# A change to a kernel

A Trainium2 kernel in raw Bass. Each change is traced through the code before it is run; then its result is given, and at the end why.

## The inputs

The reference program's inputs, by name, type and shape:

~~~text
L0_attn_embeddings: float32 [8, 256, 128]
L0_attn_Wq: float32 [16, 128, 8]
L0_attn_bq: float32 [16, 8]
L0_attn_Wk: float32 [16, 128, 8]
L0_attn_bk: float32 [16, 8]
L0_attn_Wv: float32 [16, 128, 8]
L0_attn_bv: float32 [16, 8]
L0_attn_Wo: float32 [128, 128]
L0_attn_bo: float32 [128]
L0_ffn_Wr: float32 [8, 128]
L0_ffn_br: float32 [8]
L0_ffn_W1: float32 [8, 512, 128]
L0_ffn_b1: float32 [8, 512]
L0_ffn_W2: float32 [8, 128, 512]
L0_ffn_b2: float32 [8, 128]
L0_ffn_gamma: float32 [128]
L0_ffn_beta: float32 [128]
L1_attn_miu_x: float32 [1, 1, 128]
L1_attn_lambda_: float32 [5, 1, 1, 128]
L1_attn_A_lora: float32 [128, 160]
L1_attn_B_lora: float32 [5, 32, 128]
L1_attn_td_miu: float32 [1, 1, 128]
L1_attn_td_A: float32 [128, 64]
L1_attn_td_B: float32 [64, 128]
L1_attn_u: float32 [2, 64]
L1_attn_Wr: float32 [128, 128]
L1_attn_Wk: float32 [128, 128]
L1_attn_Wv: float32 [128, 128]
L1_attn_Wg: float32 [128, 128]
L1_attn_Wo: float32 [128, 128]
L1_attn_gn_gamma: float32 [128]
L1_attn_gn_beta: float32 [128]
L1_ffn_theta: float32 [128, 128]
L1_ffn_phi: float32 [128, 128]
L1_ffn_theta_noise: float32 [128, 128]
L1_ffn_phi_noise: float32 [128, 128]
L2_attn_ln_gamma: float32 [128]
L2_attn_ln_beta: float32 [128]
L2_attn_w_qkv: float32 [128, 384]
L2_attn_b_qkv: float32 [384]
L2_attn_w_out: float32 [128, 128]
L2_attn_b_out: float32 [128]
L2_ffn_Wqkv: float32 [6, 128, 3072]
L2_ffn_q_scale: float32 [6, 64]
L2_ffn_k_scale: float32 [6, 64]
L2_ffn_Wo: float32 [6, 1024, 128]
L2_ffn_ln_g: float32 [6, 128]
L2_ffn_ln_b: float32 [6, 128]
L2_ffn_W1: float32 [6, 128, 682]
L2_ffn_b1: float32 [6, 682]
L2_ffn_W2: float32 [6, 341, 128]
L2_ffn_b2: float32 [6, 128]
L3_attn_Wqkv: float32 [128, 384]
L3_attn_Wout: float32 [128, 128]
L3_attn_bout: float32 [128]
L3_ffn_gate_kernel: float32 [128, 8]
L3_ffn_w0_kernel: float32 [8, 128, 256]
L3_ffn_w1_kernel: float32 [8, 128, 256]
L3_ffn_wo_kernel: float32 [8, 256, 128]
~~~

## The kernel

This version passes the check below. Parts that the changes do not touch are left out, as marked.

~~~python
from contextlib import ExitStack
import numpy as np
import concourse.bass as bass
from concourse import mybir
ALU = mybir.AluOpType
ACT = mybir.ActivationFunctionType
AX = mybir.AxisListType
F32 = mybir.dt.float32
BF16 = mybir.dt.bfloat16
U32 = mybir.dt.uint32
P = 128
D = 128
B, SEQ = 8, 256
TILES = B * SEQ // P
HALVES = SEQ // P
HEADS, DK = 16, 8
# ... lines 17 to 19 left out
class Signals:
    def __init__(self, nc, ctx, stage, seeded=False, **per):
        names = list(per) + ["apart"] * ("apart" not in per)
        self.sems = {name: ctx.enter_context(nc.semaphore(stage + "_" + name)) for name in names}
        self.per = per
        self.base = {name: int(seeded) for name in per}
    def __getitem__(self, name):
        return self.sems[name]
    def __call__(self, name, step, k=0):
        return self.sems[name], step * self.per[name] + (self.base[name] + k)
    def use(self, per):
        assert set(per) <= set(self.sems)
        self.per = per
# ... lines 33 to 40 left out
    def ended(self, steps, names=None):
        for name in names or self.per:
            self.base[name] += self.per[name] * steps
class Chain:
    def __init__(self, eng, signals, name, step):
        self.eng, self.signals, self.name, self.step, self.n = eng, signals, name, step, 0
# ... lines 47 to 54 left out
    def done(self):
        assert self.n == self.signals.per[self.name], (self.name, self.n)
# ... lines 57 to 66 left out
NORM_SIGNALS = dict(norm_chain=1, moments=1, var=1, rstd=1, xn=1, xT_psum=1, xT=1)
class Norm:
    def __init__(self, chip, ctx, tiles, turned=True):
        self.tiles = tiles
        sb = lambda name, shape: ctx.enter_context(chip.nc.sbuf_tensor(chip.tag + "norm_" + name, shape, F32))
# ... lines 72 to 80 left out
def norm_vector(nc, dve, sig, m, step, source, target, used, which="", settled=()):
    T = m.tiles
# ... lines 83 to 100 left out
def norm_rstd(nc, pool, sig, chip, m, step, which=""):
    pool.wait_ge(*sig("var" + which, step, 1))
    nc.gpsimd.tensor_tensor(m.rstd[:, :], m.var[:, :], chip.minus_half[:, :].to_broadcast([P, m.tiles]), ALU.pow)\
# ... lines 104 to 119 left out
TWO_PI_2 = float(np.float32(np.round((TWO_PI - TWO_PI_1) * 2 ** 20) / 2 ** 20))
# ... lines 121 to 126 left out
        sb = lambda name, shape: ctx.enter_context(nc.sbuf_tensor("angle_" + name, shape, F32))
        parts, angle, turns = sb("parts", [P, 4, D]), sb("sum", [P, 2, D]), sb("turns", [P, 2, D])
        sig = chip.once
        sig.use(dict(loaded=64, chain=10, reduced=1, set=2, entered=16 * (L1_GROUPS + 1)))
# ... lines 131 to 170 left out
def stage_l1_ffn(chip, cossin):
    nc, sig = chip.nc, chip.loop
    sig.use(L1_FFN_SIGNALS)
    T = TILES // L1_GROUPS
    with ExitStack() as ctx:
        sb = lambda name, shape: ctx.enter_context(nc.sbuf_tensor(chip.tag + name, shape, F32))
# ... lines 177 to 246 left out
        def _(pool):
            for step in range(L1_GROUPS):
                pool.wait_ge(*sig("var", step, 1))
                nc.gpsimd.tensor_tensor(norm.rstd[:, of(step)], norm.var[:, of(step)], chip.minus_half[:, :].to_broadcast([P, T]), ALU.pow)\
# ... lines 251 to 274 left out
EXPERTS = 8
TOKEN_TILES = 4
LOADS = 4
def moe_signals(gated, chunks):
    per = dict(NORM_SIGNALS, logits=1, routed=1, top=1, gap=1, exp_gap=1, h_psum=EXPERTS * chunks,
               hidden=EXPERTS * chunks, o_psum=EXPERTS, mixed=EXPERTS, x=1 if gated else 2, route_chain=10)
    if gated:
        per.update(silu=EXPERTS * chunks)
    else:
        per.update(rwT_psum=1, rwT=1, bias_psum=1, based=1, moments2=1, var2=1, rstd2=1, out_chain=3)
    return per
def stage_moe(chip, level):
    nc, T = chip.nc, TOKEN_TILES
    sig, loaded = chip.loop, chip.once
# ... lines 289 to 296 left out
    with ExitStack() as ctx:
        sb = lambda name, shape, dt=F32: ctx.enter_context(nc.sbuf_tensor(chip.tag + name, shape, dt))
        ps = lambda name, shape: ctx.enter_context(nc.psum_tensor(chip.tag + name, shape, F32))
# ... lines 300 to 306 left out
        if not gated:
            b_gate, b_up, b_down = sb("b_gate", [P, EXPERTS]), sb("b_up", [P, EXPERTS, chunks]), sb("b_down", [EXPERTS, D])
            gamma, beta = sb("gamma", [P, D]), sb("beta", [P, D])
# ... lines 310 to 330 left out
        def _(sp):
            names = [("w_gate", w_gate), ("iota", iota)]
            if not gated:
                names += [("b_gate", b_gate), ("b_up", b_up), ("b_down", b_down), ("gamma", gamma), ("beta", beta)]
# ... lines 335 to 458 left out
        def _(pool):
            def deviation(step):
                pool.wait_ge(*sig("var", step, 1))
                nc.gpsimd.tensor_tensor(norm.rstd[:, of(step)], norm.var[:, of(step)], chip.minus_half[:, :].to_broadcast([P, T]), ALU.pow)\
                  .then_inc(sig["rstd"], 1)
            def second_deviation(step):
                pool.wait_ge(*sig("var2", step, 1))
                nc.gpsimd.tensor_tensor(rstd2[:, :], var2[:, :], chip.minus_half[:, :].to_broadcast([P, T]), ALU.pow)\
# ... lines 467 to 473 left out
        def _(dve):
            def statistics(step):
                first = of(step).start
                for t in range(T):
                    ins = nc.vector.bn_stats(norm.stats[:, first + t, :], x_of(step)[:, t, :])
                ins.then_inc(sig["norm_chain"], 1)
                sig.apart(dve, "norm_chain", step, 1)
                for t in range(T):
                    ins = nc.vector.bn_aggr(norm.moments[:, first + t, :], norm.stats[:, first + t, :])
# ... lines 483 to 485 left out
            def normalize(step):
# ... lines 487 to 491 left out
                first = of(step).start
                for t in range(T):
                    ins = nc.vector.tensor_scalar(xn[:, step % 2, t, :], x_of(step)[:, t, :], norm.moments[:, first + t, 0:1],
                                                  norm.rstd[:, first + t:first + t + 1], ALU.subtract, ALU.mult)
                ins.then_inc(sig["xn"], 1)
            def choose(step):
# ... lines 498 to 501 left out
                else:
                    ins = nc.vector.tensor_tensor(logits[:, :, :], lg, b_gate[:, :].rearrange("p (a e) -> p a e", a=1).to_broadcast([P, T, EXPERTS]), ALU.add)
# ... lines 504 to 514 left out
            def route(step, chain):
# ... lines 516 to 523 left out
                ids = iota[:, :].rearrange("p (a e) -> p a e", a=1).to_broadcast(every)
                chain(nc.vector.tensor_tensor(to, ids, indexf[:, :, 0:1].to_broadcast(every), ALU.is_equal))
                chain(nc.vector.tensor_tensor(pick[:, :, :], ids, indexf[:, :, 1:2].to_broadcast(every), ALU.is_equal))
                chain(nc.vector.tensor_tensor(to, to, weights[:, :, 0:1].to_broadcast(every), ALU.mult))
                chain(nc.vector.tensor_tensor(pick[:, :, :], pick[:, :, :], weights[:, :, 1:2].to_broadcast(every), ALU.mult))
# ... lines 529 to 569 left out
            def finish_mix(step, out):
# ... lines 571 to 575 left out
                out(nc.vector.tensor_tensor(mix, mix, gamma[:, :].rearrange("p (a d) -> p a d", a=1).to_broadcast(row), ALU.mult))
                nc.vector.tensor_tensor(mix, mix, beta[:, :].rearrange("p (a d) -> p a d", a=1).to_broadcast(row), ALU.add).then_inc(sig["x"], 1)
# ... lines 578 to 631 left out
def joined(a, prefix, parts):
    columns = []
    for name, width in parts:
        v = a.pop(prefix + name) if prefix + name in a else a[name]
        v = np.asarray(v, np.float32).reshape(v.shape[0], width)
        columns.append(np.concatenate([v, np.zeros((P - v.shape[0], width), np.float32)]))
    return np.concatenate(columns, axis=1)
GROUPS, BAND = 4, 32
PAIRS = HEADS // 2
ROOM = 3
# ... lines 642 to 653 stand in the diff
        per.update(heads=2, negmax=GROUPS, negmaxT=1, q_aug=2)
    if level == 2:
        per.update(norm_chain_a=1, moments_a=1, var_a=1, rstd_a=1, xn_a=1, residual=1)
    return per
def stage_attention(chip, level):
    nc, sig, once = chip.nc, chip.loop, chip.once
    causal, softmax = level != 2, level != 3
    cut = causal and softmax
    scale = float(DK) ** -0.5
    dram = chip.dram
    T = HALVES
# ... lines 665 to 670 stand in the diff
        pack = sb("pack", [P, sum(width for _, width in ATTN_PARTS[level])])
# ... lines 672 to 679 stand in the diff
        if level == 2:
            chip.tag, tag = chip.tag + "second_", chip.tag
            second_norm = Norm(chip, ctx, 2 * T, turned=False)
            chip.tag = tag
            x1 = sb("x1", [P, T, D])
        xn, xT = sb("xn", [P, T, D]), sb("xT", [P, SEQ])
        if softmax:
            q_heads, k_heads, q_aug = (sb(name, [P, ROOM, GROUPS, SEQ]) for name in ("q_heads", "k_heads", "q_aug"))
        else:
            flat, k_heads, turned = sb("flat", [P, ROOM, 4, SEQ]), sb("k_heads", [P, ROOM, 2, GROUPS, SEQ]), sb("turned", [P, 2, 2, SEQ])
        v = sb("v", [P, ROOM, T, HEADS, BAND])
# ... lines 691 to 696 stand in the diff
        duo = ps("duo", [P, 2, T * SEQ])
        pvT = ps("pvT", [P, 2, SEQ])
        turn = ps("turn", [P, 4 * P])
        tokens2 = lambda bank: bank[:, 0:SEQ].rearrange("p (t d) -> p t d", t=T)
        kinds2 = lambda bank: bank.rearrange("p (n s) -> p n s", n=2)
        runs = lambda step: 0 <= step < B
# ... lines 703 to 706 left out
        def _(sp):
            sp.dma_start(pack[:, :], dram[f"A{level}_pack"]).then_inc(once["loaded"], 16)
            sp.dma_start(masks[:, :], dram["masks"]).then_inc(once["loaded"], 16)
        @block.tensor
        def _(pe):
            def turn_free(*before):
                for name, step, count in before:
                    if runs(step) and name in sig.per:
                        pe.wait_ge(*sig(name, step, count))
                        return
            def duo_free(*before):
                for name, step, count in before:
                    if runs(step) and name in sig.per:
# ... lines 720 to 726 left out
            def project(step):
# ... lines 728 to 730 left out
                for n, w in enumerate([wq, wk] if softmax else [wq, wk, tiles["wq_swap"], tiles["wk_swap"]]):
                    ins = nc.tensor.matmul(duo[:, n // 2, (n % 2) * SEQ:(n % 2 + 1) * SEQ], w[:, :], xT[:, :], start=True, stop=True)
# ... lines 733 to 740 left out
            def first_score(step, g):
# ... lines 742 to 746 left out
                if cut:
                    for j in range(GROUPS):
                        nc.tensor.matmul(kinds2(quad[:, j, :])[:, :, 0:P], ident_bf[:, :],
                                         mask[:, :].rearrange("p (o s) -> p o s", o=1).to_broadcast([P, T, P]),
                                         start=True, stop=False, skip_group_check=True)
                for t in range(T):
                    for j in range(GROUPS):
                        band = slice(BAND * j, BAND * (j + 1))
                        if softmax:
                            query, key = q_heads[band, step % ROOM, g, :], k_heads[band, step % ROOM, g, :]
                        else:
                            query, key = flat[band, step % ROOM, 0, :], k_heads[band, step % ROOM, 0, g, :]
                        if cut:
                            ins = nc.tensor.matmul(quad[:, j, t * P:(2 * t + 1) * P], query[:, t * P:(t + 1) * P],
                                                   key[:, 0:(t + 1) * P], start=False, stop=True, skip_group_check=True)
                        else:
                            ins = nc.tensor.matmul(quad[:, j, t * SEQ:(t + 1) * SEQ], query[:, t * P:(t + 1) * P], key,
                                                   start=True, stop=True, skip_group_check=True)
# ... lines 765 to 769 left out
                for t in range(T):
                    ins = nc.tensor.transpose(turn[:, t * P:(t + 1) * P], negmax[:, t, :], chip.ident[:, :])
                ins.then_inc(sig["negmaxT"], 1)
            def score(step, n):
                if softmax and n % 4 == 0:
                    pe.wait_ge(*sig("q_aug", step, n // 4 + 1))
# ... lines 776 to 786 stand in the diff
                        if softmax:
                            query, key = q_aug[band, step % ROOM, g, :], k_heads[band, step % ROOM, g, :]
                        else:
# ... lines 790 to 796 stand in the diff
                    pe.wait_ge(*once("set", 1))
                if g == 0:
                    pe.wait_ge(*sig("v", step, 1))
# ... lines 800 to 806 stand in the diff
                        ins = nc.tensor.matmul(pvT[BAND * j:BAND * (j + 1), g % 2, first:SEQ], v[:, step % ROOM, t, GROUPS * g + j, :],
                                               probs[:, GROUPS * g + j, t * SEQ:(t + 1) * SEQ - first], start=t == 0, stop=t == T - 1,
                                               skip_group_check=True)
                ins.then_inc(sig["pvT"], 1)
            def turn_weighed(step, half):
                pe.wait_ge(*sig("ctxr", step, half + 1))
# ... lines 813 to 828 left out
            def body(s):
# ... lines 830 to 834 left out
                if runs(s - 1):
                    duo_free(("probs", s - 1, 1))
# ... lines 837 to 842 left out
                if runs(s - 1):
                    duo_free(("probs", s - 1, 2))
# ... lines 845 to 848 left out
                if runs(s - 1):
                    duo_free(("probs", s - 1, 3))
                    score(s - 1, 3)
                if runs(s + 1):
                    duo_free(("probs", s - 1, 4), ("probs", s - 1, 3), ("probs", s - 1, 2), ("probs", s - 1, 1), ("probs", s - 2, 8), ("probs", s - 2, 7), ("probs", s - 2, 6), ("probs", s - 2, 5), ("rope", s, 1), ("heads", s, 2), ("probs", s - 2, 4), ("probs", s - 2, 3), ("probs", s - 2, 2), ("probs", s - 2, 1), ("probs", s - 3, 8), ("probs", s - 3, 7), ("probs", s - 3, 6), ("probs", s - 3, 5))
# ... lines 854 to 864 left out
                if runs(s - 1):
                    duo_free(("rope", s + 1, 1), ("heads", s + 1, 2), ("probs", s - 1, 4))
# ... lines 867 to 869 left out
                if runs(s - 1):
                    duo_free(("probs", s - 1, 5))
# ... lines 872 to 877 left out
                if runs(s - 1):
                    duo_free(("probs", s - 1, 6))
# ... lines 880 to 885 left out
                if runs(s - 1):
                    duo_free(("probs", s - 1, 7))
# ... lines 888 to 890 left out
                if runs(s):
                    duo_free(("probs", s - 1, 8), ("probs", s - 1, 7), ("probs", s - 1, 6), ("probs", s - 1, 5), ("rope", s + 1, 1), ("heads", s + 1, 2))
# ... lines 893 to 896 left out
        def _(act):
            def copy_xT(step):
# ... lines 899 to 903 left out
                if level == 2:
                    ins = nc.scalar.activation(xT[:, :], turn[:, 0:SEQ], ACT.Identity, bias=tiles["beta"][:, 0:1],
                                               scale=tiles["gamma"][:, 0:1])
# ... lines 907 to 909 left out
            def read_projection(step, half):
# ... lines 911 to 914 left out
                if softmax:
                    for g in (2 * half, 2 * half + 1):
                        for n, (to, bias) in enumerate(((q_heads, tiles["bq"]), (k_heads, tiles["bk"]))):
                            ins = nc.scalar.activation(to[:, step % ROOM, g, :], duo[:, 0, n * SEQ:(n + 1) * SEQ], ACT.Identity,
                                                       bias=bias[:, g:g + 1], scale=heads_of[:, g:g + 1])
                    ins.then_inc(sig["heads"], 1)
                else:
                    nc.scalar.activation(flat[:, step % ROOM, 0:2, :], kinds2(duo[:, 0, :]), ACT.Copy).then_inc(sig["flat"], 1)
# ... lines 923 to 928 left out
            def exponential(step, n):
# ... lines 930 to 932 left out
                to = probs[:, 2 * n:2 * n + 2, :]
                nc.scalar.activation(to, duo[:, :, 0:T * SEQ - (P if causal else 0)], ACT.Exp, scale=scale).then_inc(sig["probs"], 1)
# ... lines 935 to 983 left out
        def _(pool):
            def power(m, step, which):
                pool.wait_ge(*sig("var" + which, step, 1))
                nc.gpsimd.tensor_tensor(m.rstd[:, of(step)], m.var[:, of(step)], chip.minus_half[:, :].to_broadcast([P, T]), ALU.pow)\
# ... lines 988 to 992 left out
            def add_bias(step):
# ... lines 994 to 1000 left out
                nc.gpsimd.tensor_tensor(xs, xs, bo[:, :].rearrange("p (a d) -> p a d", a=1).to_broadcast([P, T, D]), ALU.add)\
                  .then_inc(sig["based"], 1)
            def only_heads(step, kind):
                pool.wait_ge(*(sig("rope", step, 1) if kind else sig("flat", step, 1)))
                if step >= ROOM:
                    pool.wait_ge(*(sig("scores", step - ROOM + 1) if kind else sig("first_scores", step - ROOM + 1)))
                keys = flat[:, step % ROOM, 2 * kind + 1:2 * kind + 2, :].to_broadcast([P, GROUPS, SEQ])
                of_group = heads_of[:, :].rearrange("p (g o) -> p g o", o=1).to_broadcast([P, GROUPS, SEQ])
# ... lines 1009 to 1029 left out
        def _(dve):
            def statistics(m, source, step, which):
                if step > 1:
                    dve.wait_ge(*sig("rstd" + which, step - 1))
                first = of(step).start
                for t in range(T):
                    ins = nc.vector.bn_stats(m.stats[:, first + t, :], source[:, t, :])
                ins.then_inc(sig["norm_chain" + which], 1)
                sig.apart(dve, "norm_chain" + which, step, 1)
                for t in range(T):
                    ins = nc.vector.bn_aggr(m.moments[:, first + t, :], m.stats[:, first + t, :])
# ... lines 1041 to 1043 left out
            def normalize(m, source, target, step, which):
                dve.wait_ge(*sig("rstd" + which, step, 1))
                first = of(step).start
                for t in range(T):
                    ins = nc.vector.tensor_scalar(target[:, t, :], source[:, t, :], m.moments[:, first + t, 0:1],
                                                  m.rstd[:, first + t:first + t + 1], ALU.subtract, ALU.mult)
# ... lines 1050 to 1065 left out
            def copy_v(step):
# ... lines 1067 to 1070 left out
                if step >= ROOM:
                    dve.wait_ge(*sig("pvT", step - ROOM + 1))
                vh = turn[:, 0:SEQ].rearrange("p (t h c) -> p t h c", t=T, c=DK)
                if softmax:
                    bias = tiles["bv"][:, :].rearrange("p (o h c) -> p o h c", o=1, c=DK).to_broadcast([P, T, HEADS, DK])
                    ins = nc.vector.tensor_tensor(v[:, step % ROOM, :, :, 0:DK], vh, bias, ALU.add)
# ... lines 1077 to 1082 stand in the diff
                cos, sin = (tiles["rope"][:, n:n + 1, :].to_broadcast([P, 2, SEQ]) for n in range(2))
                dve.wait_ge(*sig("proj", step, 1))
                dve.wait_ge(*sig("rope", step))
                nc.vector.tensor_tensor(turned[:, 1], kinds2(duo[:, 1, :]), sin, ALU.mult).then_inc(sig["rope_chain"], 1)
                dve.wait_ge(*sig("flat", step, 1))
                nc.vector.tensor_tensor(turned[:, 0], kinds2(duo[:, 0, :]), cos, ALU.mult).then_inc(sig["rope_chain"], 1)
                dve.wait_ge(*sig("rope_chain", step, 2))
                nc.vector.tensor_tensor(flat[:, step % ROOM, 2:4, :], turned[:, 0], turned[:, 1], ALU.add).then_inc(sig["rope"], 1)
            def reduce(step, g):
                if softmax:
# ... lines 1093 to 1097 left out
                    if causal:
# ... lines 1099 to 1119 left out
            def divide(step, half):
# ... lines 1121 to 1131 left out
                for t in range(T):
                    ins = nc.vector.tensor_tensor(context[:, t, 2 * half:2 * half + 2, :, :], weighed[:, 2 * t:2 * t + 2, :, 0:DK],
                                                  to[:, 2 * t:2 * t + 2].to_broadcast([P, 2, GROUPS, DK]), ALU.mult)
                ins.then_inc(sig["context"], 1)
            def add_output(step):
                dve.wait_ge(*sig("out_psum", step, 1))
                dve.wait_ge(*sig("based", step, 1))
                xs = x_of(step)
                nc.vector.tensor_tensor(xs, tokens2(turn), xs, ALU.add).then_inc(sig["x"], 1)
            def body(s):
                if runs(s + 3):
# ... lines 1143 to 1148 stand in the diff
                    add_output(s - 3)
                if softmax and runs(s - 1):
# ... lines 1151 to 1174 stand in the diff
    sig.ended(B)
    once.ended(1)
RW_HEADS, HS = 2, 64
LORA_R, TD_R = 32, 64
MIXES = 5
LANES = P // LORA_R
KEYS = 32
INNER_LEVELS, OUTER_LEVELS = 6, 3
# ... lines 1183 to 1189 left out
RW_PARTS = [("miu_x", 1), ("lambda", MIXES), ("td_miu", 1), ("u", 1), ("gamma", 1), ("beta", 1), ("A", MIXES * LORA_R),
            ("B4", LANES * D), ("B5", D), ("td_A", TD_R), ("td_B", D), ("wr", D), ("wk", D), ("wv", D), ("wg", D), ("wo", D),
            ("level_masks", INNER_LEVELS * KEYS)]
def stage_rwkv(chip):
    nc, dram, sig, once = chip.nc, chip.dram, chip.loop, chip.once
    sig.use(RW_SIGNALS)
    once.use(dict(loaded=16, set=1))
    T = HALVES
    with ExitStack() as ctx:
        sb = lambda name, shape, dt=F32: ctx.enter_context(nc.sbuf_tensor(chip.tag + name, shape, dt))
        ps = lambda name, shape: ctx.enter_context(nc.psum_tensor(chip.tag + name, shape, F32))
        pack = sb("pack", [P, sum(width for _, width in RW_PARTS)])
        tiles = views(pack, RW_PARTS)
# ... lines 1203 to 1221 left out
        runs = lambda step: 0 <= step < B
# ... lines 1223 to 1231 left out
        def _(pe):
# ... lines 1233 to 1255 left out
            def project_lora(step):
# ... lines 1257 to 1260 left out
                for f in range(MIXES):
                    at = f % LANES * LORA_R
                    ins = nc.tensor.matmul(turn[at:at + LORA_R, f // LANES, :], tiles["A"][:, f * LORA_R:(f + 1) * LORA_R], xm[:, :],
                                           start=True, stop=True, skip_group_check=True)
# ... lines 1265 to 1292 left out
            def level(step, n):
# ... lines 1294 to 1304 left out
                for b in range(SEQ // KEYS if n < INNER_LEVELS else SEQ // (2 * half)):
                    first = KEYS * b if n < INNER_LEVELS else 2 * half * b
                    other = first if n < INNER_LEVELS else first + half
                    row, t = first % P, first // P
                    for h in range(RW_HEADS):
# ... lines 1310 to 1316 left out
                        ins = nc.tensor.matmul(to, keys[head(h), first:first + half], queries[head(h), other:other + half],
                                               start=True, stop=True, skip_group_check=True)
                ins.then_inc(sig["levels" if n < INNER_LEVELS else "outer_levels"], 1)
            def weigh(step):
# ... lines 1321 to 1327 left out
                for h in range(RW_HEADS):
                    by, vh = weights[:, step % 2, h, :, :], v[:, step % MORE, :, head(h)]
                    to = [y[:, t * P + HS * h:t * P + HS * (h + 1)] for t in range(T)]
                    nc.tensor.matmul(to[0], by[:, 0, :], vh[:, 0, :], start=True, stop=True, skip_group_check=True)
                    nc.tensor.matmul(to[1], by[:, 2, :], vh[:, 0, :], start=True, stop=False, skip_group_check=True)
                    ins = nc.tensor.matmul(to[1], by[:, 1, :], vh[:, 1, :], start=False, stop=True, skip_group_check=True)
# ... lines 1334 to 1399 left out
        def _(act):
# ... lines 1401 to 1465 left out
            def scale_y(step):
                act.wait_ge(*sig("ynT_psum", step, 1))
                act.wait_ge(*sig("gated", step))
                nc.scalar.activation(ynT[:, :], turn[:, 0, :], ACT.Identity, bias=tiles["beta"][:, 0:1],
                                     scale=tiles["gamma"][:, 0:1]).then_inc(sig["ynT"], 1)
# ... lines 1471 to 1494 left out
        def _(pool):
            def deviation(step):
# ... lines 1497 to 1499 left out
                nc.gpsimd.tensor_tensor(norm.rstd[:, of(step)], norm.var[:, of(step)], chip.minus_half[:, :].to_broadcast([P, T]), ALU.pow)\
                  .then_inc(sig["rstd"], 1)
            def add_xT(step):
# ... lines 1503 to 1505 left out
                nc.gpsimd.tensor_tensor(mixd[:, step % 2, :, :], mixd[:, step % 2, :, :],
                                        xT[:, step % MORE:step % MORE + 1, :].to_broadcast([P, MIXES, SEQ]), ALU.add).then_inc(sig["mixed"], 1)
# ... lines 1508 to 1514 left out
            def update_k(step, n):
# ... lines 1516 to 1523 left out
                nc.gpsimd.tensor_tensor(mine, mine, other.to_broadcast([P, SEQ >> n, 1 << (n - 1)]), ALU.mult)\
                  .then_inc(sig["k_update" if n < INNER_LEVELS else "k_outer"], 1)
            def y_deviation(step):
# ... lines 1527 to 1529 left out
                nc.gpsimd.tensor_tensor(y_rstd[:, step % 2, :], y_var[:, step % 2, :],
                                        chip.minus_half[:, :].to_broadcast([P, T * RW_HEADS]), ALU.pow).then_inc(sig["y_rstd"], 1)
# ... lines 1532 to 1558 left out
        def _(dve):
            def statistics(step):
# ... lines 1561 to 1563 left out
                first = of(step).start
                for t in range(T):
                    ins = nc.vector.bn_stats(norm.stats[:, first + t, :], x_of(step)[:, t, :])
                ins.then_inc(sig["norm_chain"], 1)
                sig.apart(dve, "norm_chain", step, 1)
                for t in range(T):
                    ins = nc.vector.bn_aggr(norm.moments[:, first + t, :], norm.stats[:, first + t, :])
# ... lines 1571 to 1573 left out
            def normalize(step):
# ... lines 1575 to 1577 left out
                first = of(step).start
                for t in range(T):
                    ins = nc.vector.tensor_scalar(xn[:, step % 2, t, :], x_of(step)[:, t, :], norm.moments[:, first + t, 0:1],
                                                  norm.rstd[:, first + t:first + t + 1], ALU.subtract, ALU.mult)
# ... lines 1582 to 1618 left out
            def update_r(step, n):
# ... lines 1620 to 1627 left out
                nc.vector.tensor_tensor(mine, mine, other.to_broadcast([P, SEQ >> n, 1 << (n - 1)]), ALU.mult)\
                  .then_inc(sig["r_update" if n < INNER_LEVELS else "r_outer"], 1)
            def mask(step):
# ... lines 1631 to 1633 left out
                by = tiles["level_masks"][:, :].rearrange("p (o x) -> p o x", o=1).to_broadcast([P, T, width])
# ... lines 1635 to 1676 left out
            def body(s):
                if runs(s - 3):
                    mask(s - 3)
# ... lines 1680 to 1725 left out
REACH = QBLOCK + WINDOW
# ... lines 1727 to 1739 left out
STACK_SIGNALS = dict(xsT=1, proj=CHUNKS + HALVES, square=CHUNKS, norm2=CHUNKS, half_turns=CHUNKS,
                     turn_sum=CHUNKS, clamped=CHUNKS, rnorm=CHUNKS, qk=CHUNKS, qkT_psum=2 * CHUNKS, qkT=2 * CHUNKS,
                     v=HALVES, vwin0=16 * VPIECES, vwin1=16 * VPIECES, scores=QUADS, negmax=QUADS, shifted=QUADS, probs=QUADS,
# ... lines 1743 to 1746 left out
def stage_stack(chip):
    nc, dram, att, layer_sig, once = chip.nc, chip.dram, chip.loop, chip.layer, chip.once
    once.use(dict(set=4, loaded=64, tables=DEPTH))
    with ExitStack() as ctx:
        sb = lambda name, shape, dt=F32: ctx.enter_context(nc.sbuf_tensor(chip.tag + name, shape, dt))
        ps = lambda name, shape: ctx.enter_context(nc.psum_tensor(chip.tag + name, shape, F32))
# ... lines 1753 to 1758 left out
        ident_bf, band = sb("ident_bf", [P, P], BF16), sb("band", [P, 2 * HALVES, REACH], BF16)
# ... lines 1760 to 1767 left out
        shifted, probs = sb("shifted", [P, 2, 2, 2 * HALVES, REACH]), sb("probs", [P, 2, 2, 2 * HALVES, REACH])
# ... lines 1769 to 1790 left out
        runs = lambda step: not isinstance(step, int) or 0 <= step < STEPS
# ... lines 1792 to 1801 left out
        with nc.Block() as block:
            @block.gpsimd
            def _(pool):
                nc.gpsimd.memset(z[:, :, 0:1], 0.0).then_inc(once["set"], 1)
                nc.gpsimd.memset(zc[:, 0:1], 0.0).then_inc(once["set"], 1)
                for b in range(B):
                    pool.wait_ge(*att("var", b, 1))
                    nc.gpsimd.tensor_tensor(m.rstd[:, of_entry(b)], m.var[:, of_entry(b)], chip.minus_half[:, :].to_broadcast([P, HALVES]), ALU.pow)\
# ... lines 1810 to 1864 left out
            def _(sp):
                sp.dma_start(base[:, :, :, :], dram["T_base"]).then_inc(once["loaded"], 16)
                sp.dma_start(rows[:, :, :, :, :], dram["T_rows"]).then_inc(once["loaded"], 16)
                sp.dma_start(ident_bf[:, :], dram["ident_bf"]).then_inc(once["loaded"], 16)
# ... lines 1869 to 1879 left out
        def _(sp):
# ... lines 1881 to 1901 left out
            with sp.Fori(0, DEPTH - 1) as layer:
                first = layer * B
# ... lines 1904 to 1910 left out
                load(layer + 1, "wo", "wo", *att("out_psum", first + 7, 1))
                both(first + 8)
                for name in ("w1", "w2", "cols"):
                    load(layer + 1, name, "ffn", *att("z", first + 7 + B, 2))
# ... lines 1915 to 1919 left out
        def _(pe):
# ... lines 1921 to 1948 left out
            def score(step, m):
# ... lines 1950 to 1954 left out
                for h in range(2):
                    nc.tensor.matmul(score_psum[:, h, 0:2 * HALVES * REACH], ident_bf[:, :],
                                     band[:, :, :].rearrange("p t k -> p (t k)"), start=True, stop=False,
                                     skip_group_check=True)
                for i in range(2):
                    for t in range(HALVES):
                        for c in range(2):
                            for h in range(2):
# ... lines 1963 to 1967 left out
                                ins = nc.tensor.matmul(score_psum[c * QBLOCK:(c + 1) * QBLOCK, h, at:end],
                                                       qkT[of_head, 0, 2 * m + i, block * QBLOCK:(block + 1) * QBLOCK],
                                                       qkT[of_head, 1, 2 * m + i, first_key:(block + 1) * QBLOCK],
                                                       start=False, stop=i == 1 and t == HALVES - 1, skip_group_check=True)
                ins.then_inc(att["scores"], 1)
            def turn_probs(step, n):
                pe.wait_ge(*att("probs", step, n // 2 + 1))
                pe.wait_ge(*att("probsT", step, n))
                for h in range(2):
                    for t in range(HALVES):
                        ins = nc.tensor.transpose(flip[0:REACH, (2 * h + t) * P:(2 * h + t + 1) * P],
                                                  probs[:, (n // 2) % 2, h, (n % 2) * HALVES + t, :], chip.ident[:, :])
                ins.then_inc(att["probsT_psum"], 1)
            def weigh(step, n):
# ... lines 1982 to 1985 left out
                for h in range(2):
                    for t in range(HALVES):
                        for c in range(2):
                            block = slice(c * QBLOCK, (c + 1) * QBLOCK)
                            ins = nc.tensor.matmul(pv[block, h, t, :], probsT[:, n % 2, h, t, block],
                                                   v_win[:, 2 * t + c, 2 * n + h, :], start=True, stop=True,
                                                   skip_group_check=True)
# ... lines 1993 to 2154 left out
        def _(act):
# ... lines 2156 to 2180 left out
            def exponential(step, m):
# ... lines 2182 to 2184 left out
                nc.scalar.activation(probs[:, m % 2], shifted[:, m % 2], ACT.Exp).then_inc(att["probs"], 1)
# ... lines 2186 to 2293 left out
        def _(pool):
# ... lines 2295 to 2300 left out
            def power(step, n):
# ... lines 2302 to 2308 left out
                nc.gpsimd.tensor_tensor(rnorm[:, n, :], clamped[:, n, :], chip.minus_half[:, :].to_broadcast([P, LH]), ALU.pow)\
                  .then_inc(att["rnorm"], 1)
            def scale(step, n):
# ... lines 2312 to 2314 left out
                nc.gpsimd.tensor_tensor(heads, heads, rnorm[:, n, :].rearrange("p (h o) -> p h o", o=1).to_broadcast([P, LH, LD]),
                                        ALU.mult).then_inc(att["qk"], 1)
            def deviation(step):
                pool.wait_ge(*att("var", step, 1))
                nc.gpsimd.tensor_tensor(rstd[:, :], var[:, :], chip.minus_half[:, :].to_broadcast([P, HALVES]), ALU.pow)\
# ... lines 2320 to 2355 left out
        def _(dve):
            def rotate(step, n):
# ... lines 2358 to 2370 left out
                nc.vector.tensor_tensor(out[:, 0], heads, cos.to_broadcast([P, LH, LD]), ALU.mult)
                for half in range(2):
                    to, source = (slice(0, LD // 2), slice(LD // 2, LD))[::1 if half == 0 else -1]
                    ins = nc.vector.tensor_tensor(out[:, 1, :, to], heads[:, :, source], sin[:, :, to].to_broadcast([P, LH, LD // 2]),
# ... lines 2375 to 2382 left out
            def shift(step, m):
# ... lines 2384 to 2388 left out
                if m > 1 or follows(step):
                    dve.wait_ge(*att("probs", step, m - 1))
                nc.vector.tensor_tensor(shifted[:, m % 2], scores, negmax[:, m % 2].to_broadcast([P, 2, 2 * HALVES, REACH]), ALU.add)\
                  .then_inc(att["shifted"], 1)
            def divide(step, n):
# ... lines 2394 to 2400 left out
                nc.vector.tensor_tensor(to, pv[:, :, :, 0:LD], rsum[:, n % 2].to_broadcast([P, 2, HALVES, LD]), ALU.mult)\
# ... lines 2402 to 2525 left out
        for number, (level, part) in enumerate(stages):
# ... lines 2527 to 2545 left out
def kernel(**inputs):
# ... lines 2547 to 2550 left out
    for name, a in layout(inputs).items():
        a = np.ascontiguousarray(a)
# ... lines 2553 to 2558 left out
def layout(inputs):
    w = {name: np.asarray(a) for name, a in inputs.items()}
    a = {"x": w["L0_attn_embeddings"], "ident": np.eye(P, dtype=np.float32)}
# ... lines 2562 to 2564 left out
    a["iota"] = rows(np.arange(EXPERTS, dtype=np.float32))
# ... lines 2566 to 2574 left out
    a["L3_w_down"] = split(w["L3_ffn_wo_kernel"])
    attention_layout(w, a, rows)
    rwkv_layout(w, a)
    stack_layout(w, a)
    return a
def attention_layout(w, a, rows):
# ... lines 2581 to 2587 stand in the diff
    a["heads_of"] = (row // DK == group).astype(np.float32)
    a["aug_of"] = (row == DK * ((group + 1) % GROUPS)).astype(np.float32)
    def of_heads(v, elsewhere=0.0):
        return np.where(a["heads_of"] > 0, mixed(v.reshape(1, D)).T, elsewhere).astype(np.float32)
    heads = lambda v: v.transpose(1, 0, 2).reshape(D, D)
# ... lines 2593 to 2603 left out
    q3, k3, v3 = (w["L3_attn_Wqkv"][:, n * D:(n + 1) * D] for n in range(3))
    a["A3_wq"], a["A3_wk"], a["A3_wv"] = mixed(q3), mixed(k3), v3
    a["A3_wq_swap"], a["A3_wk_swap"] = mixed(q3[:, pairs]), mixed(k3[:, pairs])
    a["A3_wo"], a["A3_bo"] = w["L3_attn_Wout"], rows(w["L3_attn_bout"])
    theta = np.power(np.float32(10000.0), (-2.0 * (np.arange(DK // 2, dtype=np.float32) - 1.0) / DK).astype(np.float32))
    angle = (np.arange(SEQ, dtype=np.float32)[:, None] * theta.astype(np.float32)[None, :]).astype(np.float64)
# ... lines 2610 to 2618 stand in the diff
    a["RW_miu_x"], a["RW_td_miu"], a["RW_u"] = (column(w["L1_attn_" + n]) for n in ("miu_x", "td_miu", "u"))
    a["RW_gamma"], a["RW_beta"] = column(w["L1_attn_gn_gamma"]), column(w["L1_attn_gn_beta"])
    a["RW_lambda"] = w["L1_attn_lambda_"].reshape(MIXES, D).T
    a["RW_A"] = w["L1_attn_A_lora"]
    lanes = np.zeros((LANES, LORA_R, LANES, D), np.float32)
    lanes[np.arange(LANES), :, np.arange(LANES), :] = w["L1_attn_B_lora"][:LANES]
# ... lines 2625 to 2628 left out
    key, query = np.arange(P)[:, None, None] % KEYS, np.arange(KEYS)[None, None, :]
    size = 1 << np.arange(INNER_LEVELS)[None, :, None]
    within = (key // size == query // size) & (key % size < size // 2) & (query % size >= size // 2)
    a["RW_level_masks"] = np.where(size == 1, key == query, within).astype(np.float32).reshape(P, INNER_LEVELS * KEYS)
    a["RW_pack"] = joined(a, "RW_", RW_PARTS)
def stack_layout(w, a):
# ... lines 2635 to 2640 left out
    w2 = np.zeros((depth, FF_CHUNKS * P, D), np.float32)
    w2[:, :FF] = t["W2"]
    a["T_w2"] = w2.reshape(depth, FF_CHUNKS, P, D).transpose(0, 2, 1, 3)
    b1 = np.zeros((depth, 2, FF_CHUNKS * P), np.float32)
    b1[:, :, :FF] = t["b1"].reshape(depth, 2, FF)
    b1 = b1.reshape(depth, 2 * FF_CHUNKS, P).transpose(0, 2, 1)
    a["T_cols"] = np.concatenate([b1] + [t[n][:, :, None] for n in ("ln_g", "ln_b", "b2")], axis=2)
    swap = lambda v: np.roll(v, LD // 2, axis=-1)
    scales = np.stack([t["q_scale"], swap(t["q_scale"]), t["k_scale"], swap(t["k_scale"])], axis=1)
    a["T_rows"] = np.broadcast_to(scales[None, :, :, None, :], (P, depth, 4, 1, LD))
    half = np.arange(0, LD, 2, dtype=np.float32)
    inv_freq = (1.0 / np.power(np.float32(10000.0), half / LD)).astype(np.float32)
    n = np.arange(SEQ, dtype=np.float32)
    freqs = (n[:, None] * inv_freq[None, :]).astype(np.float64)
    factor = ((half + 0.4 * LD) / (1.4 * LD)).astype(np.float64)[None, :] ** ((n - SEQ // 2) / (WINDOW // 2))[:, None]
    cos, sin, factor = (np.concatenate([v, v], axis=1) for v in (np.cos(freqs), np.sin(freqs), factor))
    sin = sin * np.where(np.arange(LD) < LD // 2, -1.0, 1.0)
    base = np.stack([8 * cos * factor, 8 * sin * factor, cos / factor, sin / factor])
    a["T_base"] = base.astype(np.float32).reshape(4, HALVES, P, LD).transpose(2, 0, 1, 3)
# ... lines 2660 to 2662 left out
    blocks = [np.where(seen & (key + QBLOCK * n >= 0), 0.0, MASKED) for n in range(BLOCKS)]
    band = np.stack([np.concatenate(blocks[2 * t:2 * t + 2], axis=0) for t in range(HALVES)], axis=1)
    a["T_band"] = np.tile(band, (1, 2, 1)).astype(mybir.dt.np(BF16))
~~~

## The check

Each version is built for the chip and then run in the instruction-level simulator with its race detector on. The run must end, and the outputs must be finite and agree with the reference within bounds. A version can fail by a data race, a semaphore race, a deadlock, NaN or inf, wrong values, a read of memory that it has not written, or a refusal by the build. The simulator fills memory that was never written with NaN and refuses most reads of bytes that still belong to an earlier tile. The race detector takes semaphore waits and drains, with what follows from them, as order. Queue order serves between TensorE's matmuls and transposes, except in the row-tile case below; on another engine it does not order a compute instruction's write after an earlier compute instruction's read, whatever the distance. It also counts as data races, when nothing orders them, two engines on one PSUM bank and 32-partition quadrant, reads included; two matmuls from different row tiles of one tiling mode into one bank and quadrant; and two Pool instructions in which different Q7 cores both read or both write the same 16 partitions, the cores being counted from each operand's start partition. A wait on an engine's compute instruction covers its earlier compute instructions. Most reads of SBUF or PSUM bytes last written under another tensor's name are refused, padding included.

## Change 1, to the kernel above

~~~diff
--- before.py
+++ after.py
@@ -642,12 +642,14 @@
 _every = [("wq", D), ("wk", D), ("wv", D), ("heads_of", GROUPS)]
 _softmax = [("bq", GROUPS), ("bk", GROUPS), ("aug_of", GROUPS), ("bv", D)]
 _last = [("bo", D), ("wo", D)]
-ATTN_PARTS = {0: _every + _softmax + _last, 2: [("gamma", 1), ("beta", 1)] + _every + _softmax + _last,
-              3: _every + [("wq_swap", D), ("wk_swap", D), ("rope", 2 * SEQ)] + _last}
+ATTN_PARTS = {0: _every + _softmax + [("limits", P)] + _last, 2: [("gamma", 1), ("beta", 1)] + _every + _softmax + _last,
+              3: _every + [("wq_swap", D), ("wk_swap", D), ("rope", 2 * SEQ), ("limits", P)] + _last}
 def attention_signals(level):
     per = dict(norm_chain=1, moments=1, var=1, rstd=1, xn=1, based=1, xT_psum=1, xT=1, proj=1, v_psum=1, v=1,
                first_scores=GROUPS, scores=PAIRS, probs=PAIRS, pvT=GROUPS, ctxr=2, ctx_psum=2, ctx_chain=2,
                context=2, ctxT_psum=1, ctxT=1, out_psum=1, x=1)
+    if level != 2:
+        per.update(kept=PAIRS)
     if level == 3:
         per.update(flat=1, rope=1, rope_chain=2, k_heads=2, den_probs=GROUPS, den=GROUPS)
     else:
@@ -665,6 +667,7 @@
     sig.use(attention_signals(level))
     once.use(dict(loaded=32, set=3 if softmax else 1))
     drained = "negmax" if softmax else "den_probs"
+    usable = "kept" if causal else "probs"
     with ExitStack() as ctx:
         sb = lambda name, shape, dt=F32: ctx.enter_context(nc.sbuf_tensor(chip.tag + name, shape, dt))
         ps = lambda name, shape: ctx.enter_context(nc.psum_tensor(chip.tag + name, shape, F32))
@@ -672,8 +675,8 @@
         tiles = views(pack, ATTN_PARTS[level])
         if not softmax:
             tiles["rope"] = tiles["rope"].rearrange("p (n s) -> p n s", n=2)
-        masks = sb("masks", [P, 3 * P], BF16)
-        ident_bf, mask, maskT = (masks[:, n * P:(n + 1) * P] for n in range(3))
+        masks = sb("masks", [P, 2 * P], BF16)
+        ident_bf, mask = (masks[:, n * P:(n + 1) * P] for n in range(2))
         wq, wk, wv, wo, bo = (tiles[n] for n in ("wq", "wk", "wv", "wo", "bo"))
         heads_of = tiles["heads_of"]
         first_norm = Norm(chip, ctx, 2 * T, turned=False)
@@ -691,6 +694,7 @@
         negmax = sb("negmax", [P, T, P]) if softmax else None
         den_exp, den = (None, None) if softmax else (sb("den_exp", [P, 2, GROUPS, T, SEQ]), sb("den", [P, 3, T, HEADS]))
         probs = sb("probs", [P, HEADS, T * SEQ - (P if causal else 0)])
+        diagonals = probs[:, :, :].rearrange("p h (b s) -> p h b s", s=P)[:, :, 0:3:2, :]
         ctxr = sb("ctxr", [P, 2, 2 * SEQ])
         rden, context, ctxT = sb("rden", [P, 2, 2 * T, GROUPS, 1]), sb("context", [P, T, GROUPS, GROUPS, DK]), sb("ctxT", [P, SEQ])
         quad = ps("quad", [P, GROUPS, T * SEQ])
@@ -776,11 +780,6 @@
                 elif n == 0:
                     pe.wait_ge(*sig("k_heads", step, 2))
                 g, heads = n // 2, (2 * (n % 2), 2 * (n % 2) + 1)
-                if causal:
-                    for side in range(2):
-                        nc.tensor.matmul(kinds2(duo[:, side, :])[:, :, 0:P], ident_bf[:, :],
-                                         maskT[:, :].rearrange("p (o s) -> p o s", o=1).to_broadcast([P, T, P]),
-                                         start=True, stop=False, skip_group_check=True)
                 for t in range(T):
                     for side, j in enumerate(heads):
                         band = slice(BAND * j, BAND * (j + 1))
@@ -790,7 +789,7 @@
                             query, key = flat[band, step % ROOM, 2, :], k_heads[band, step % ROOM, 1, g, :]
                         first = t * P if causal else 0
                         ins = nc.tensor.matmul(duo[:, side, t * SEQ:(t + 1) * SEQ - first], key[:, t * P:(t + 1) * P],
-                                               query[:, first:SEQ], start=not causal, stop=True, skip_group_check=True)
+                                               query[:, first:SEQ], start=True, stop=True, skip_group_check=True)
                 ins.then_inc(sig["scores"], 1)
             def weigh(step, g):
                 if step == 0 and g == 0:
@@ -800,7 +799,7 @@
                     pe.wait_ge(*sig("ctxr", step))
                 elif g == 2:
                     pe.wait_ge(*sig("ctxr", step, 1))
-                pe.wait_ge(*sig("probs", step, 2 * g + 2))
+                pe.wait_ge(*sig(usable, step, 2 * g + 2))
                 for t in range(T):
                     first = t * P if causal else 0
                     for j in range(GROUPS):
@@ -1077,6 +1076,11 @@
                 else:
                     ins = nc.vector.tensor_copy(v[:, step % ROOM, :, :, 0:DK], vh)
                 ins.then_inc(sig["v"], 1)
+            def keep_past(step, n):
+                dve.wait_ge(*sig("probs", step, n + 1))
+                own = diagonals[:, 2 * n:2 * n + 2]
+                limits = tiles["limits"].rearrange("p (h t s) -> p h t s", h=1, t=1).to_broadcast([P, 2, T, P])
+                nc.vector.tensor_tensor(own, own, limits, ALU.min).then_inc(sig["kept"], 1)
             def rotate(step):
                 if step == 0:
                     dve.wait_ge(*once("loaded", 1))
@@ -1143,6 +1147,8 @@
                     first_statistics(s + 3)
                 if runs(s - 1):
                     reduce(s - 1, 3)
+                if causal and runs(s - 2):
+                    keep_past(s - 2, 5)
                 if level == 2 and runs(s + 1):
                     second_normalize(s + 1)
                 if runs(s - 3):
@@ -1151,24 +1157,38 @@
                     add_negmax(s - 1, 0)
                 if softmax and runs(s - 1):
                     add_negmax(s - 1, 1)
+                if causal and runs(s - 2):
+                    keep_past(s - 2, 6)
                 if runs(s):
                     reduce(s, 0)
+                if causal and runs(s - 2):
+                    keep_past(s - 2, 7)
+                if causal and runs(s - 1):
+                    keep_past(s - 1, 0)
                 if runs(s - 2):
                     divide(s - 2, 0)
                 if runs(s + 2):
                     first_normalize(s + 2)
                 if runs(s):
                     reduce(s, 1)
+                if causal and runs(s - 1):
+                    keep_past(s - 1, 1)
                 if runs(s - 2):
                     divide(s - 2, 1)
+                if causal and runs(s - 1):
+                    keep_past(s - 1, 2)
                 if level == 2 and runs(s + 2):
                     second_statistics(s + 2)
                 if runs(s + 1):
                     copy_v(s + 1)
+                if causal and runs(s - 1):
+                    keep_past(s - 1, 3)
                 if not softmax and runs(s + 1):
                     rotate(s + 1)
                 if runs(s):
                     reduce(s, 2)
+                if causal and runs(s - 1):
+                    keep_past(s - 1, 4)
             for s in range(-3, B + 3):
                 body(s)
             dve.wait_ge(*sig("x", B - 1, 1))
@@ -2581,7 +2601,7 @@
     bf16 = mybir.dt.np(BF16)
     a["ident_bf"] = np.eye(P, dtype=np.float32).astype(bf16)
     above = np.triu(np.full((P, P), MASKED, np.float32), 1)
-    a["mask"], a["maskT"] = above.astype(bf16), np.ascontiguousarray(above.T).astype(bf16)
+    a["mask"] = above.astype(bf16)
     pairs = np.arange(D) ^ 1
     mixed = lambda v: v.reshape(-1, GROUPS, GROUPS, DK).transpose(0, 2, 1, 3).reshape(v.shape)
     row, group = np.arange(P)[:, None] % BAND, np.arange(GROUPS)[None, :]
@@ -2610,9 +2630,10 @@
     sign = np.tile([-1.0, 1.0], DK // 2)
     tables = [np.repeat(np.cos(angle), 2, axis=1), np.repeat(np.sin(angle), 2, axis=1) * sign]
     a["A3_rope"] = np.stack([np.tile(t, HEADS).astype(np.float32).T for t in tables], axis=1)
+    a["A0_limits"] = a["A3_limits"] = np.where(above.T < 0, 0.0, np.finfo(np.float32).max).astype(np.float32)
     for level, parts in ATTN_PARTS.items():
         a[f"A{level}_pack"] = joined(a, f"A{level}_", parts)
-    a["masks"] = np.concatenate([a["ident_bf"], a.pop("mask"), a.pop("maskT")], axis=1)
+    a["masks"] = np.concatenate([a["ident_bf"], a.pop("mask")], axis=1)
     del a["heads_of"], a["aug_of"]
 def rwkv_layout(w, a):
     column = lambda v: v.reshape(D, 1)
~~~

### Trace

1. Hunks in the diff's order.
- `ATTN_PARTS`: a `("limits", P)` column block joins the packs of levels 0 and 3, not 2.
- `attention_signals`: `kept=PAIRS` (8 per step) when `level != 2`.
- `stage_attention`: `usable` is `"kept"` if causal, else `"probs"`.
- `masks`: from 3·P to 2·P bf16 columns; `maskT` goes.
- `diagonals`: a view of `probs`, blocks 0 and 2 of three 128-column blocks per head.
- `score`: the causal mask matmuls into `duo` go; the score matmul has `start=True`.
- `weigh`: waits on `usable` at 2g+2.
- `keep_past(step, n)`: new VectorE in-place min on `probs`, increments `kept`.
- `body` of VectorE: eight guarded calls, 5, 6, 7 for step s-2 and 0 to 4 for s-1.
- Layout: `maskT` dropped; `A0_limits` and `A3_limits` added; `masks` narrower.

2. Pack and DMA. `joined` pops `A0_limits`, shape (128,128), and reshapes it to width 128, matching `("limits", P)`. The tile width is the sum over `ATTN_PARTS[level]`, and the array is built from the same list. `masks` holds 2·128 columns in SBUF and two concatenated 128-column arrays in DRAM. Both loads still add 16, so `loaded=32` holds. `a.pop("mask")` empties the temporary name, and no printed line reads `maskT` afterwards. Space grows by 512 B per partition and shrinks by 256 B, a small net change.

3. Geometry of `probs`. Causal width is 512-128 = 384. For t=0 the score output is `duo[:, side, 0:256]`: keys 0..127 on partitions, queries 0..255 on columns. Its diagonal block is columns 0..127. For t=1, `first`=128 and the output is columns 256..383, queries 128..255, all diagonal. `exponential` copies columns 0..383, so the diagonal blocks are b=0 and b=2, exactly `0:3:2`. Block 1 (queries 128..255 over keys 0..127) is wholly allowed. The selection is right.

4. Orientation and value. `above` is nonzero for column > row, as query rows against key columns. `above.T` then has partition = key, column = query, masked where key > query. There the limit is 0, elsewhere the largest fp32. Exp is non-negative, so min yields 0 or leaves the value. The sign of `MASKED` is not printed, but an additive mask that makes exp vanish has to be negative, so `above.T < 0` selects the triangle.

5. Can an unmasked exp do harm? At level 0, q_aug subtracts a maximum found from `quad`, which `first_score` still masks under `cut`. A future key may exceed that maximum, so a masked entry may be above 1. Overflow needs scale·difference above about 88, with DK = 8 and scale 0.354. Even +inf would become min(inf, 0) = 0 before PE reads it. Inputs are normalized; weights are unprinted. At level 3 the allowed scores already go through exp with no maximum taken off, and the masked ones come from the same projections. This stays a small residual risk of an inf on the way.

6. PSUM flags. Formerly a mask matmul with `start=True` opened the bank and scores accumulated. Now, in bank side 0: t=0 `start=True` writes columns 0..255, then t=1 `start=True` clears the bank's bits and writes 256..383. The Trainium skill's PSUM page says `first_mm` clears bits, not data, so columns 0..255 survive. Nothing accumulates later. Every column ACT reads is written in this group.

7. Row tiles. Side 0 uses band j=2·(n%2), side 1 the next; each bank sees one band within a call. n=0 puts band 0 in bank 0 and n=1 puts band 2 there: is that a row-tile conflict without the full-height mask matmul between? `duo_free(("probs", s - 1, 1))` precedes the second score group, and the later ones wait likewise on `probs` 2 to 7 or on `rope`/`heads` of the projection between. Those increments follow ACT's or VectorE's reading of the earlier results, which closes the question. The last `duo_free` of the body, with `probs` s-1 at 8, stands where `score(s, 0)` appears to be issued.

8. Removed waits: the deleted loop held no wait. `q_aug` and `k_heads` waits stand above it and remain. Its operands came from the same `masks` load that `first_score` still uses at level 0; at level 3 PE merely stops reading that tile.

9. Operand legality of `keep_past`. `own` is [128, 2, 2, 128] fp32 in SBUF, a partition dim plus three. `limits` is reshaped to [P,1,1,P] and broadcast to [P,2,2,P]. Both inputs start at partition 0, so no quadrant mismatch arises. In-place min over the identical pattern is elementwise. Is `limits` loaded before VectorE reads it? `probs` at n+1 follows ACT, which follows PE's matmul with weights from the same pack; the PE load wait is left out, but those weights sit in that one DMA.

10. `kept` counts. Step 0: calls 0..4 in body(1), 5..7 in body(2), total 8 = PAIRS. Step 4: bodies 5 and 6. Step 7: bodies 8 and 9, inside range(-3, 11). The n order is 0..7 always. `weigh(step, g)` waits 8·step+2g+2, which means pairs up to 2g+1, heads 4g to 4g+3, the heads it reads. Registration of the name in `chip.loop` is left out; `use` asserts it.

11. Overwrite. `exponential(step+1, n)` writes the bytes `keep_past(step, n)` wrote. Its wait is in left-out lines 930 to 932; `probs` has one copy, so that wait must already order ACT behind PE's reading. PE's `pvT` increment now comes after `kept`, so the same wait covers VectorE too.

12. Deadlock. VectorE in body s waits probs(s-1, 4) in keep 3, then does `rotate(s+1)`. PE issues `score(s-1,3)` before the projection and `score(s-1,4)` only after `rope(s+1,1)`. Keep 4, needing probs(s-1, 5), stands after `rotate`, so there is no cycle. Keep 0 needs `score(s-1,0)`, whose q_aug comes from `add_negmax(s-1, ...)` earlier in the same VectorE body.

13. Next, `divide(s-2,0)` needs groups 0 and 1: kept 4, supplied in body s-1. `divide(s-2,1)` needs kept 8: keep 7 precedes it. `copy_v(s+1)` needs pvT of s-2, again after keep 7. Could PE place `weigh(s-2,3)` ahead of `first_score(s,0)`, which `reduce(s,0)` awaits before keep 7? The calls of `weigh` in PE's body are left out, so this order cannot be settled; the printed lines form no cycle.

14. Level 2: `usable` is `"probs"`, `causal` false, the flag was already `start=True`. Nothing changes there but the narrower `masks`.

15. Weighing. No certain fault emerges. The remaining doubts are a cycle through the unseen PE order and an inf on the way. The riskiest new access is the in-place write to `probs`, closed by `pe.wait_ge(*sig(usable, step, 2 * g + 2))` ahead of the reads and by `pvT` behind them. The forecast is that the version should pass.

Verdict before the run: it passes the check (chance of passing: 86 in 100).

### Result

The version passed the check. It also gave the right result on a Trainium2 chip.

## Why change 1 passed

A near version produced NaN or inf:

~~~text
NonfiniteError: in_A0_pack has 8256 nonfinite elements, 7.072368421052631%
~~~

From that version to this one:

~~~diff
--- before.py
+++ after.py
@@ -2631,5 +2631,5 @@
     tables = [np.repeat(np.cos(angle), 2, axis=1), np.repeat(np.sin(angle), 2, axis=1) * sign]
     a["A3_rope"] = np.stack([np.tile(t, HEADS).astype(np.float32).T for t in tables], axis=1)
-    a["A0_limits"] = a["A3_limits"] = np.where(above.T < 0, 0.0, np.inf).astype(np.float32)
+    a["A0_limits"] = a["A3_limits"] = np.where(above.T < 0, 0.0, np.finfo(np.float32).max).astype(np.float32)
     for level, parts in ATTN_PARTS.items():
         a[f"A{level}_pack"] = joined(a, f"A{level}_", parts)
~~~

The change moves the causal mask from an additive matmul before the exp to `ALU.min` on `probs` after it. The place nearest to breaking is the limit for allowed entries, which must pass every exp value and still be finite. The layout line puts 0.0 where `above.T < 0` and `np.finfo(np.float32).max` elsewhere, so a finite non-negative exp is kept or becomes 0.

The near version wrote `np.inf` there. Its message names an input, `in_A0_pack`. `above.T` is nonzero strictly below the diagonal, so the inf stood on and above it, where a 128 by 128 triangle has 128·129/2 = 8256 entries, exactly the count reported. The level 0 pack is 388 + 140 + 128 + 256 = 912 columns wide, and 8256/(128·912) = 7.0724%, the percentage reported. So the limits block accounts for every bad element. The rule, that an input pack may hold no inf, comes from the message; min against inf would by itself leave a finite exp unchanged.

The data stays ordered through `pe.wait_ge(*sig(usable, step, 2 * g + 2))`, with `kept` incremented in the order 0 to 7. A second `start=True` in a bank clears bits, not data, by the PSUM skill page, so the first tile's scores survive.

The trace in hindsight. The forecast was right. Step 4 decided the value: it read the limit as "the largest fp32", though it did not ask whether the pack must be finite. Steps 10 and 12 closed the counts and the `rotate` order. Step 11 rested on the left-out wait of `exponential`, step 13 on the unseen `weigh` calls, step 9 on PE's left-out load wait, and step 7 partly on where `score(s, 0)` "appears to be issued". Step 5 guessed at the size of unmasked scores. The pass settles, for the inputs tested, that no non-finite value was caught and that no deadlock or race was found; other weights are not run.

To carry over. When an additive mask before exp becomes a min with a table loaded as an input, check that the pass-through value is finite as well as large enough, and that the reader waits for the min rather than the exp.
